# A change to a kernel

A Trainium2 kernel in raw Bass. Each change is traced through the code before it is run; then its result is given, and at the end why.

## The inputs

The reference program's inputs, by name, type and shape:

~~~text
x: float32 [2, 1024, 256]
ctx_1024: float32 [2, 154, 256]
mask_BxS2_bf1: bool [2, 154]
mask_Bx1xSxS2_if1: int32 [2, 1, 1024, 154]
L0_attn_W_DKV: float32 [256, 64]
L0_attn_W_UK: float32 [64, 256]
L0_attn_W_UV: float32 [64, 256]
L0_attn_W_UQ: float32 [256, 256]
L0_attn_W_O: float32 [256, 256]
L0_xattn_gm: float32 [256]
L0_xattn_bm: float32 [256]
L0_xattn_gl: float32 [256]
L0_xattn_bl: float32 [256]
L0_xattn_Wq: float32 [256, 1024]
L0_xattn_Wk: float32 [256, 1024]
L0_xattn_Wv: float32 [256, 1024]
L0_xattn_Wo: float32 [1024, 256]
L0_ffn_router_w: float32 [256, 8]
L0_ffn_router_b: float32 [8]
L0_ffn_expert_w: float32 [8, 256, 256]
L0_ffn_expert_b: float32 [8, 256]
L1_attn_Wqkv: float32 [768, 256]
L1_attn_bqkv: float32 [768]
L1_attn_Wproj: float32 [256, 256]
L1_attn_bproj: float32 [256]
L1_xattn_Wq: float32 [256, 256]
L1_xattn_bq: float32 [256]
L1_xattn_Wk: float32 [256, 256]
L1_xattn_bk: float32 [256]
L1_xattn_Wv: float32 [256, 256]
L1_xattn_bv: float32 [256]
L1_xattn_Wo: float32 [256, 256]
L1_xattn_bo: float32 [256]
L1_ffn_w_gate: int32 [768, 256]
L1_ffn_w_up: int32 [768, 256]
L1_ffn_w_down: int32 [256, 768]
L2_attn_in_proj_w: float32 [256, 1024]
L2_attn_conv_w: float32 [512, 4]
L2_attn_conv_b: float32 [512]
L2_attn_x_proj_w: float32 [512, 48]
L2_attn_dt_proj_w: float32 [16, 512]
L2_attn_dt_proj_b: float32 [512]
L2_attn_A_log: float32 [512, 16]
L2_attn_D: float32 [512]
L2_attn_out_proj_w: float32 [512, 256]
L2_attn_ln_g: float32 [256]
L2_attn_ln_b: float32 [256]
L2_attn_ff_w1: float32 [256, 1024]
L2_attn_ff_b1: float32 [1024]
L2_attn_ff_w2: float32 [1024, 256]
L2_attn_ff_b2: float32 [256]
L2_xattn_w_sim: float32 [768]
L2_xattn_b_sim: float32 [1]
L2_xattn_W_qv: float32 [1024, 256]
L2_xattn_b_qv: float32 [256]
L2_ffn_ln1_w: float32 [256]
L2_ffn_ln2_w: float32 [256]
L2_ffn_wq: float32 [256, 256]
L2_ffn_wk: float32 [256, 256]
L2_ffn_wv: float32 [256, 256]
L2_ffn_wo: float32 [256, 256]
L2_ffn_gate_w: float32 [8, 256]
L2_ffn_w1: float32 [8, 512, 256]
L2_ffn_w2: float32 [8, 256, 512]
L2_ffn_w3: float32 [8, 512, 256]
L3_attn_W_DQ: float32 [128, 16]
L3_attn_W_UQ: float32 [16, 128]
L3_attn_W_DKV: float32 [256, 16]
L3_attn_W_UKV: float32 [32, 256]
L3_attn_W_QR: float32 [64, 16]
L3_attn_W_KR: float32 [64, 16]
L3_attn_W_O: float32 [16, 16]
L3_attn_q_norm_w: float32 [16]
L3_attn_k_norm_w: float32 [16]
L3_xattn_Wq: float32 [256, 256]
L3_xattn_Wk: float32 [256, 256]
L3_xattn_Wv: float32 [256, 256]
L3_xattn_Wo: float32 [256, 256]
L3_xattn_bo: float32 [256]
L3_ffn_wq: float32 [256, 256]
L3_ffn_bq: float32 [256]
L3_ffn_wk: float32 [256, 256]
L3_ffn_bk: float32 [256]
L3_ffn_wv: float32 [256, 256]
L3_ffn_bv: float32 [256]
L3_ffn_wo: float32 [256, 256]
L3_ffn_bo: float32 [256]
L3_ffn_ln1_g: float32 [256]
L3_ffn_ln1_b: float32 [256]
L3_ffn_ln2_g: float32 [256]
L3_ffn_ln2_b: float32 [256]
L3_ffn_wr: float32 [256, 8]
L3_ffn_w1: float32 [8, 256, 1024]
L3_ffn_b1: float32 [8, 1024]
L3_ffn_w2: float32 [8, 1024, 256]
L3_ffn_b2: float32 [8, 256]
~~~

## The kernel

This version passes the check below. Parts that the changes do not touch are left out, as marked.

~~~python
from contextlib import ExitStack
import numpy as np
import concourse.bass as bass
from concourse import mybir
F32 = mybir.dt.float32
BF16 = mybir.dt.bfloat16
I32 = mybir.dt.int32
U8 = mybir.dt.uint8
F32R = mybir.dt.float32r
ALU = mybir.AluOpType
ACT = mybir.ActivationFunctionType
AX = mybir.AxisListType
NEG = -1e30
S = 1024
NT = 16
KC = 154
# ... lines 17 to 29 left out
    def then_inc(self, mark, key):
        if self.inst is None:
            assert key not in mark.at, key
            mark.n += mark.unit
            mark.at[key] = mark.n
        else:
            self.inst.then_inc(mark.sem, mark.unit)
class Engine:
    def __init__(self, real, own):
        self.real, self.own, self.past = real, own, {}
    def wait_ge(self, mark, key):
        if self.real is not None and self.past.get(id(mark), 0) < mark.at[key]:
            self.past[id(mark)] = mark.at[key]
            self.real.wait_ge(mark.sem, mark.at[key])
# ... lines 44 to 51 left out
    def matmul(self, *a, **k):
        return Step(self.real and self.real.matmul(*a, **k))
    def transpose(self, *a, **k):
        return Step(self.real and self.real.transpose(*a, **k))
    def activation(self, *a, **k):
        return Step(self.real and self.real.activation(*a, **k))
    def tensor_tensor(self, *a, **k):
        return Step(self.real and self.real.tensor_tensor(*a, **k))
    def tensor_scalar(self, *a, **k):
        return Step(self.real and self.real.tensor_scalar(*a, **k))
# ... lines 62 to 65 left out
    def tensor_reduce(self, *a, **k):
        return Step(self.real and self.real.tensor_reduce(*a, **k))
    def tensor_copy(self, *a, **k):
        return Step(self.real and self.real.tensor_copy(*a, **k))
    def memset(self, *a, **k):
        return Step(self.real and self.real.memset(*a, **k))
    def reciprocal(self, *a, **k):
        return Step(self.real and self.real.reciprocal(*a, **k))
# ... lines 74 to 88 left out
    def take(self, dims, dt=F32, p0=0, p1=128):
        n = int(np.prod(dims))
        off = self.at
        self.at += n if dt in (F32, I32) else (n + 1) // 2
        assert self.at <= self.hi, (self.at, self.hi)
        return self.view(off, dims, dt, p0, p1)
# ... lines 95 to 104 left out
        self.PS = ctx.enter_context(nc.psum_tensor("PS", [128, 8, 512], F32))
        self.split_scratch = False
        self.mm = Mark(ctx.enter_context(nc.semaphore("s_pe_results")))
        self.av = Mark(ctx.enter_context(nc.semaphore("s_act_results")))
        self.vv = Mark(ctx.enter_context(nc.semaphore("s_dve_results")))
        self.gv = Mark(ctx.enter_context(nc.semaphore("s_pool_results")))
# ... lines 111 to 116 left out
        take = self.fixed.take
        self.X = take([NT, D])
        self.XNT = take([2, 2048])
        self.consts = take([840])
        c = self.consts
        self.ident, self.anti, self.rep16 = c[:, 0:128], c[:, 128:256], c[0:16, 256:384]
# ... lines 123 to 125 left out
        self.ctxT = take([2, 308])
        self.ones = take([128])
# ... lines 128 to 155 left out
    def act(self, e):
        pass
    def dve(self, e):
        pass
    def pool(self, e):
        pass
# ... lines 162 to 164 left out
    def __init__(self, K, heap, name, dt=F32):
# ... lines 166 to 174 left out
class Norm(Stage):
    def __init__(self, K, tag, src, xn, mul=None, add=None, eps=1e-5, twice=False, heap=None):
        self.K, self.tag, self.src, self.xn, self.mul, self.add, self.eps, self.twice = K, tag, src, xn, mul, add, eps, twice
# ... lines 178 to 181 left out
    def dve(self, e):
        vv, av, tag = self.K.vv, self.K.av, self.tag
        for r, (st, mv, sd, rs) in enumerate(self.st):
            src = self.src if r == 0 else self.xn
            def root(g):
                s_ = slice(4 * g, 4 * g + 4)
# ... lines 188 to 194 left out
            def scale(g):
                s_ = slice(4 * g, 4 * g + 4)
# ... lines 197 to 210 left out
    def act(self, e):
        vv, av, mm, tag = self.K.vv, self.K.av, self.K.mm, self.tag
        for r, (st, mv, sd, rs) in enumerate(self.st):
            for g in range(4):
                e.wait_ge(vv, (tag, r, "var", g))
                e.activation(sd[:, 4 * g:4 * g + 4], sd[:, 4 * g:4 * g + 4], ACT.Sqrt).then_inc(av, (tag, r, "sd", g))
        self.turned(e)
    def turned(self, e):
        K, tag = self.K, self.tag
        for k in range(4):
            for c in range(2):
                e.wait_ge(K.mm, (tag, "turn", k, c))
                dst, src = K.XNT[:, c, 512 * k:512 * k + 512], K.PS[:, 2 * k + c, :]
                if self.mul is None:
                    e.activation(dst, src, ACT.Copy).then_inc(K.av, (tag, "T", k, c))
                elif self.add is None:
                    e.activation(dst, src, ACT.Copy, scale=self.mul(c)).then_inc(K.av, (tag, "T", k, c))
                else:
                    e.activation(dst, src, ACT.Identity, scale=self.mul(c), bias=self.add(c)).then_inc(K.av, (tag, "T", k, c))
    def pe(self, e):
        K, tag = self.K, self.tag
# ... lines 232 to 241 left out
class Rms(Norm):
    def __init__(self, K, tag, src, xn, mul, eps):
        self.K, self.tag, self.src, self.xn, self.mul, self.add, self.eps = K, tag, src, xn, mul, None, eps
# ... lines 245 to 249 left out
    def act(self, e):
        K, tag = self.K, self.tag
# ... lines 252 to 258 left out
        for g in range(4):
            s_ = slice(4 * g, 4 * g + 4)
# ... lines 261 to 265 left out
    def dve(self, e):
        K, tag = self.K, self.tag
        def root(g):
            s_ = slice(4 * g, 4 * g + 4)
# ... lines 270 to 273 left out
        for g in range(4):
            s_ = slice(4 * g, 4 * g + 4)
# ... lines 276 to 282 left out
class Project(Stage):
    def __init__(self, K, tag, O, wo, dst):
        self.K, self.tag, self.O, self.wo, self.dst = K, tag, O, wo, dst
    def pe(self, e):
        K, tag = self.K, self.tag
        def turn(k):
            for c in range(2):
                bk = (2 * k + c) % 4
# ... lines 291 to 309 left out
    def act(self, e):
        K, tag = self.K, self.tag
        for k in range(4):
            for c in range(2):
                e.wait_ge(K.mm, (tag, "turn", k, c))
                e.activation(K.XNT[:, c, 512 * k:512 * k + 512], K.PS[:, (2 * k + c) % 4, :], ACT.Copy).then_inc(K.av, (tag, "T", k, c))
    def dve(self, e):
        K, tag = self.K, self.tag
# ... lines 318 to 323 left out
class AddBias(Stage):
    def __init__(self, K, tag, dst, bias, ready=None):
        self.K, self.tag, self.dst, self.bias, self.ready = K, tag, dst, bias, ready
    def pool(self, e):
        if self.ready is not None:
            e.wait_ge(self.ready, "all")
        for k in range(4):
            v = self.dst[:, 4 * k:4 * k + 4, :]
            e.tensor_tensor(v, v, bc(self.bias.unsqueeze(1), [128, 4, D]), ALU.add).then_inc(self.K.gv, (self.tag, k))
class Meet(Stage):
    def __init__(self, K, name):
        self.K, self.name = K, name
    def pe(self, e):
        e.meet(self.K.marks, self.name)
    act = dve = pool = sp = pe
class Attention(Stage):
# ... lines 340 to 342 left out
        self.K, self.tag, self.KV, self.causal = K, tag, KV, causal
# ... lines 344 to 357 left out
        self.nm = scr.take([4, 4])
        self.ri = scr.take([4, 4, 1])
# ... lines 360 to 390 left out
        for at, _, p in line:
# ... lines 392 to 397 left out
        self.use, self.by_use, self.turns = {}, [], {}
# ... lines 399 to 425 left out
        K, tag = self.K, self.tag
# ... lines 427 to 457 left out
        K = self.K
# ... lines 459 to 469 left out
    def pe_piece(self, e, p):
        K, tag, PS = self.K, self.tag, self.K.PS
# ... lines 472 to 477 left out
        elif p[0] == "turn":
            _, s, w, z = p
            rows = self.work[w][1]
            ST = self.ST[self.number(s, w) % 3]
# ... lines 482 to 522 left out
        _, u, i, half = p
# ... lines 524 to 532 left out
        K, tag, PS = self.K, self.tag, self.K.PS
# ... lines 534 to 554 left out
        K, tag = self.K, self.tag
# ... lines 556 to 580 left out
        K, tag, PS = self.K, self.tag, self.K.PS
# ... lines 582 to 629 left out
    def turned(self, p):
        _, s, w, z = p
        t, rows = self.work[w][0:2]
        dst = (self.qS if z == 0 else self.kS)[s % 2]
        pb = self.K.PS[:, self.bank(p), :].bitcast(BF16).rearrange("p (h n) -> p h n", h=8)
        return dst[0:QM, :, 128 * t:128 * t + rows], pb[0:QM, :, 0:rows]
# ... lines 636 to 640 left out
        K, tag, PS = self.K, self.tag, self.K.PS
# ... lines 642 to 659 left out
        K, tag = self.K, self.tag
# ... lines 661 to 665 left out
        K, tag = self.K, self.tag
        _, s, w = p
# ... lines 668 to 679 left out
        K, tag, PS = self.K, self.tag, self.K.PS
# ... lines 681 to 711 left out
                e.tensor_reduce(self.nm, m2, AX.X, ALU.max, negate=True).then_inc(K.vv, (tag, "nm", u))
            else:
                e.tensor_scalar(self.nm, m2[:, :, :, 0], -1.0, None, ALU.mult).then_inc(K.vv, (tag, "nm", u))
# ... lines 715 to 746 left out
    def fill(self, e):
        K, tag = self.K, self.tag
        zero = self.vE + self.ST + self.Mst
# ... lines 750 to 763 left out
        K, tag = self.K, self.tag
        if p[0] != "split":
            return
        _, s, w = p
# ... lines 768 to 796 left out
    def pool(self, e):
        for p in self.first:
            self.pool_piece(e, p)
        for pieces in self.slots:
            for p in pieces:
                self.pool_piece(e, p)
# ... lines 803 to 805 left out
    def pool(self, e):
        self.att.fill(e)
# ... lines 808 to 813 left out
    def act(self, e):
        if "act" in self.engines:
            e.wait_ge(self.load, "all")
# ... lines 817 to 819 left out
    def pool(self, e):
        if "pool" in self.engines:
            e.wait_ge(self.load, "all")
# ... lines 823 to 832 left out
        self.K = K
        self.c, self.x, self.t = K.load("d_const"), K.load("d_x"), K.load("d_ctx")
    def sp(self, e):
        K = self.K
# ... lines 837 to 842 left out
        K = self.K
# ... lines 844 to 853 left out
    def act(self, e):
        e.wait_ge(self.x, "all")
        e.wait_ge(self.t, "all")
    def pool(self, e):
        e.wait_ge(self.c, "all")
        e.wait_ge(self.x, "all")
        e.wait_ge(self.t, "all")
# ... lines 861 to 874 left out
        self.K, self.tag, self.dkv, self.ckv = K, tag, dkv, ckv
    def pe(self, e):
        K = self.K
# ... lines 878 to 881 left out
    def act(self, e):
        K = self.K
        for k in (0, 2):
            e.wait_ge(K.mm, (self.tag, k))
            e.activation(self.ckv[32 * k:32 * k + 64, 0:512], K.PS[0:64, k, :], ACT.Copy).then_inc(K.av, (self.tag, k))
    def dve(self, e):
        K = self.K
# ... lines 889 to 901 left out
        self.K, self.tag = K, tag
        take = K.scr.take
# ... lines 904 to 906 left out
        K = self.K
# ... lines 908 to 915 left out
        K = self.K
# ... lines 917 to 920 left out
        K, vv, tag = self.K, self.K.vv, self.tag
# ... lines 922 to 935 left out
        vv, key = self.K.vv, lambda k: (self.tag, what, k)
# ... lines 937 to 948 left out
        self.K, self.w = K, K.W[2]
# ... lines 950 to 956 left out
        take = K.scr.take
# ... lines 958 to 963 left out
        K, PS = self.K, self.K.PS
# ... lines 965 to 992 left out
    def act(self, e):
        K = self.K
        self.router.act_softmax(e)
        for k in range(4):
            e.wait_ge(K.mm, ("2 GT", k))
            if k >= 2:
                e.wait_ge(K.mm, ("2 bias", k - 2, 1))
            e.activation(self.GT[0:8, k % 2], K.PS[0:8, k % 2, :].rearrange("p (j n) -> p j n", j=4), ACT.Copy).then_inc(K.av, ("2 GT", k))
    def dve(self, e):
        K, X, G, PS = self.K, self.K.X, self.G, self.K.PS
# ... lines 1003 to 1029 left out
        self.K, self.w = K, K.W[3]
# ... lines 1031 to 1033 left out
        take = K.scr.take
# ... lines 1035 to 1045 left out
        K, PS = self.K, self.K.PS
# ... lines 1047 to 1058 left out
    def act(self, e):
        for i in range(8):
            e.wait_ge(self.K.vv, ("3 s-max", i))
            e.activation(self.ex[i % 2], self.sc[i % 2], ACT.Exp, scale=0.25).then_inc(self.K.av, ("3 exp", i))
    def dve(self, e):
        K, PS, vv = self.K, self.K.PS, self.K.vv
# ... lines 1065 to 1099 left out
    def pool(self, e):
        K = self.K
        for i in range(8):
            x = i % 2
            V = self.qk[x][:, :, 512:768]
            e.wait_ge(K.vv, ("3 p", i))
            for c in range(2):
                e.tensor_tensor(self.pr[x][:, 1, c].rearrange("p (h d) -> p h d", d=16), V[:, c].rearrange("p (h d) -> p h d", d=16),
                                bc(self.ex[x][:, 1, c].unsqueeze(2), [128, 16, 16]), ALU.mult).then_inc(K.gv, ("3 pv", i, c))
# ... lines 1109 to 1113 left out
    def __init__(self, K, name, n, heap=None):
# ... lines 1115 to 1117 left out
def stages_4(K):
    w = K.W[4]
    row = Row(K, "pk4r", 1024)
    att = Attention(K, "a4", KC, False)
    att.wq = segments_of(w.to[:, 0:1536])
    att.bias = row.to[:, 0:768].rearrange("p (s n) -> p s n", s=2)
# ... lines 1124 to 1126 left out
class Dequant(Stage):
    def __init__(self, K, w):
        self.K, self.w = K, w
    def dve(self, e):
        wf = self.w.to.bitcast(F32)
        e.wait_ge(self.w.ready, "all")
        for k in (0, 2):
            s_ = slice(1536 * k, 1536 * k + 1536)
            e.tensor_scalar(wf[:, s_], self.w.to[:, s_], 1.0 / 127.0, None, ALU.mult).then_inc(self.K.vv, ("dequant", k))
    def pool(self, e):
        s_ = slice(1536, 3072)
        e.wait_ge(self.w.ready, "all")
        e.tensor_scalar(self.w.to.bitcast(F32)[:, s_], self.w.to[:, s_], 1.0 / 127.0, None, ALU.mult).then_inc(self.K.gv, ("dequant", 1))
class Swiglu(Stage):
    def __init__(self, K, tag, nf, wg, wu, wd):
        self.K, self.tag, self.nf, self.wg, self.wu, self.wd = K, tag, nf, wg, wu, wd
# ... lines 1143 to 1145 left out
        K, tag, PS, nf = self.K, self.tag, self.K.PS, self.nf
# ... lines 1147 to 1171 left out
    def act(self, e):
        K, tag = self.K, self.tag
        for n in range(4 * self.nf):
            y = n % self.nf % 2
            e.wait_ge(K.mm, (tag, "up", n, 0))
            if n >= 2:
                e.wait_ge(K.vv, (tag, "h", *divmod(n - 2, self.nf)))
            e.activation(self.sg[y], K.PS[:, 2 * y, :], ACT.Silu).then_inc(K.av, (tag, "silu", n))
    def dve(self, e):
        K, tag, X, nf = self.K, self.tag, self.K.X, self.nf
# ... lines 1182 to 1207 left out
class CrossNorm(Stage):
    def __init__(self, K, big):
        self.K, self.big = K, big
        self.ct = K.view(big.ct_at, [4, D])
        take = K.scr.take
# ... lines 1213 to 1215 left out
    def act(self, e):
        K, g = self.K, self.big
        e.wait_ge(K.vv, "1 ctx var")
        e.activation(self.sd, self.sd, ACT.Sqrt).then_inc(K.av, "1 ctx sd")
        for i in range(4):
            b, z = i // 2, i % 2
            rows = 128 if z == 0 else 26
            e.wait_ge(K.mm, ("1 ctx", i))
            for c in range(2):
                k0 = KC * b + 128 * z
                e.activation(g.fT[:, c, k0:k0 + rows], K.PS[:, i, 128 * c:128 * c + rows], ACT.Identity, scale=g.g[:, 2, c:c + 1],
                             bias=g.g[:, 3, c:c + 1]).then_inc(K.av, ("1 ctx", i, c))
    def dve(self, e):
        K, g, ct = self.K, self.big, self.ct
# ... lines 1230 to 1249 left out
        K = self.K
# ... lines 1251 to 1258 left out
        self.K, self.big = K, big
        self.ct, self.mk8, self.ready = ctx.ct, ctx.mk8, ctx.ready
    def sp(self, e):
        K, ctx = self.K, self.K.ins["ctx"]
# ... lines 1263 to 1268 left out
        K, g = self.K, self.big
# ... lines 1270 to 1287 left out
class BigCross(Stage):
# ... lines 1289 to 1293 left out
        self.K = K
# ... lines 1295 to 1307 left out
        take = K.scr.take
# ... lines 1309 to 1321 left out
        self.nm = take([2, 8])
# ... lines 1323 to 1355 left out
        self.banks, self.before = {}, {}
# ... lines 1357 to 1386 left out
    def earlier(self, pr, d, n=1):
# ... lines 1388 to 1390 left out
        K = self.K
# ... lines 1392 to 1407 left out
        K, PS = self.K, self.K.PS
# ... lines 1409 to 1451 left out
        K, PS = self.K, self.K.PS
        _, pr, i = p
# ... lines 1454 to 1471 left out
        K, PS = self.K, self.K.PS
# ... lines 1473 to 1483 left out
        K = self.K
# ... lines 1485 to 1500 left out
        K = self.K
# ... lines 1502 to 1522 left out
        K = self.K
# ... lines 1524 to 1559 left out
        K, PS = self.K, self.K.PS
# ... lines 1561 to 1575 left out
    def dve_piece(self, e, p):
        K, PS, X = self.K, self.K.PS, self.K.X
# ... lines 1578 to 1596 left out
        elif p[0] == "fin1":
# ... lines 1598 to 1605 left out
            nm = self.nm.rearrange("p j q -> p q j")
# ... lines 1607 to 1617 left out
        K = self.K
# ... lines 1619 to 1632 left out
        K = self.K
# ... lines 1634 to 1637 left out
        K = self.K
# ... lines 1639 to 1671 left out
        K = self.K
# ... lines 1673 to 1686 left out
    K.split_scratch = True
    K.scr.at = LOW + RRW
# ... lines 1689 to 1691 left out
    K.scr.at = big.xn_at
    xn = K.scr.take([NT, D])
    K.scr.at = end
    norm = Norm(K, "n1", K.X, xn, mul=lambda c: big.g[:, 0, c:c + 1], add=lambda c: big.g[:, 1, c:c + 1], twice=True)
    K.split_scratch = False
    both = ("pe", "act", "dve", "pool")
    return [Wait(K.W[1][0].ready, both), Wait(K.W[1][1].ready, both), BigRows(K, big, ctx), norm, Meet(K, "n1"), ctx, Meet(K, "ctx1"), big]
class Mamba(Stage):
    passes = 4
    def __init__(self, K):
        self.K = K
# ... lines 1703 to 1715 left out
        take = K.scr.take
# ... lines 1717 to 1744 left out
        K, b = self.K, sq % 2
# ... lines 1746 to 1750 left out
        K, PS = self.K, self.K.PS
# ... lines 1752 to 1759 left out
        K, PS = self.K, self.K.PS
# ... lines 1761 to 1785 left out
        K = self.K
# ... lines 1787 to 1792 left out
        K = self.K
# ... lines 1794 to 1801 left out
        K = self.K
# ... lines 1803 to 1818 left out
        K = self.K
# ... lines 1820 to 1829 left out
        K = self.K
# ... lines 1831 to 1839 left out
        K, PS = self.K, self.K.PS
# ... lines 1841 to 1864 left out
        K = self.K
# ... lines 1866 to 1879 left out
        K = self.K
# ... lines 1881 to 1905 left out
    def act_before(self, e, sq):
        K, PS = self.K, self.K.PS
        for c in range(4):
# ... lines 1909 to 1913 left out
            for half in range(2):
                e.wait_ge(K.mm, ("6 xp", sq, c, half))
                e.activation(self.xp[x][:, 3 + 512 * half:515 + 512 * half], PS[:, 2 * x + half, :], ACT.Copy).then_inc(K.av, ("6 xp", sq, c, half))
# ... lines 1917 to 1919 left out
    def act_delta(self, e, sq):
        K, PS = self.K, self.K.PS
        for half in range(2):
            e.wait_ge(K.mm, ("6 dbc", sq, half))
            e.activation(self.dbl[0:16, self.half(half)], PS[0:16, 4 + half, :], ACT.Copy).then_inc(K.av, ("6 dbl", sq, half))
        e.wait_ge(K.mm, ("6 BT", sq))
        e.activation(self.BT.rearrange("p t n -> p (t n)"), PS[:, 6, 0:128], ACT.Copy).then_inc(K.av, ("6 BT", sq))
        for half in range(2):
            for c in range(4):
                e.wait_ge(K.mm, ("6 dt", sq, half, c))
                e.activation(self.de[:, c, self.half(half)], PS[:, c, :], ACT.Abs, bias=self.dtb[:, c:c + 1]).then_inc(K.av, ("6 abs", sq, half, c))
        for half in range(2):
            d = self.de[:, :, self.half(half)]
            e.wait_ge(K.av, ("6 abs", sq, half, 3))
            e.activation(d, d, ACT.Exp, scale=-1.0).then_inc(K.av, ("6 exp", sq, half))
        for half in range(2):
            d = self.de[:, :, self.half(half)]
            e.wait_ge(K.av, ("6 exp", sq, half))
            e.activation(d, d, ACT.Ln, bias=K.ones[:, 0:1]).then_inc(K.av, ("6 ln", sq, half))
    def act_turned(self, e, sq, half):
        K = self.K
        for tb in range(4 * half, 4 * half + 4):
            e.wait_ge(K.mm, ("6 duT", sq, tb))
            e.activation(self.duT[:, tb, 0:256], K.PS[:, (tb + 4) % 8, 0:256], ACT.Copy).then_inc(K.av, ("6 duT", sq, tb))
    def act_spread(self, e, sq, k):
        K = self.K
# ... lines 1946 to 1958 left out
        for c in range(4):
            t = e.activation(self.dA[x][:, c, :], self.de[:, c, self.half(half)], ACT.Exp, scale=self.An[:, c, n:n + 1])
        t.then_inc(K.av, ("6 dA", sq, k))
        e.wait_ge(K.mm, ("6 C", sq, k))
        e.activation(self.Cs[k % 3], K.PS[:, 7, :], ACT.Copy).then_inc(K.av, ("6 C", sq, k))
    def act_gate(self, e, sq, half):
        K = self.K
# ... lines 1966 to 1969 left out
    def act_out(self, e, sq, tiles):
        K = self.K
        for i in tiles:
# ... lines 1973 to 1975 left out
            e.activation(self.MO[:, 8 * (sq % 2) + i, :] if sq < 2 else self.tmp[i % 2], K.PS[:, 4 + i % 2, 0:256],
                         ACT.Copy).then_inc(K.av, ("6 out", sq, i))
    def act_flip(self, e):
        K = self.K
# ... lines 1980 to 1983 left out
        for k in range(4):
            for c in range(2):
                e.wait_ge(K.mm, ("6 z", 1, 1, 3))
                e.wait_ge(K.mm, ("6 flip", "turn", k, c))
                e.activation(K.XNT[:, c, 512 * k:512 * k + 512], K.PS[:, 4 + (2 * k + c) % 4, :], ACT.Copy).then_inc(K.av, ("6 flip", "T", k, c))
    def act(self, e):
        K = self.K
        e.activation(self.An, self.alog, ACT.Exp).then_inc(K.av, "6 A")
        self.act_before(e, 0)
        self.act_delta(e, 0)
        for sq in range(self.passes):
# ... lines 1995 to 1999 left out
            for k in range(32):
                if k < 16:
                    for g in range(2):
                        c2 = slice(2 * g, 2 * g + 2)
                        e.wait_ge(K.vv, ("6 h", sq, k, 2 * g + 1))
                        e.activation(self.hl[:, k, c2], self.h[k % 2][:, c2, 511], ACT.Copy).then_inc(K.av, ("6 last", sq, k, g))
# ... lines 2006 to 2018 left out
        K, cw = self.K, self.cw
# ... lines 2020 to 2032 left out
    def dve_parts(self, e, sq):
        K, bcs, rbc, mid = self.K, self.bcs, self.rbc, self.mid
        for half in range(2):
            s_ = self.half(half)
# ... lines 2037 to 2040 left out
            e.tensor_copy(bcs[0:32, s_], src).then_inc(K.vv, ("6 b hi", sq, half))
            e.wait_ge(K.vv, ("6 b hi", sq, half))
            e.tensor_tensor(rbc[0:32, 0:512], src, bcs[0:32, s_], ALU.subtract).then_inc(K.vv, ("6 b rest", sq, half))
            e.wait_ge(K.vv, ("6 b rest", sq, half))
            e.tensor_copy(bcs[32:64, s_], rbc[0:32, 0:512]).then_inc(K.vv, ("6 b mid", sq, half))
            e.tensor_copy(mid[0:32, 0:512], rbc[0:32, 0:512]).then_inc(K.vv, ("6 b mid2", sq, half))
            e.wait_ge(K.vv, ("6 b mid2", sq, half))
            e.tensor_tensor(bcs[64:96, s_], rbc[0:32, 0:512], mid[0:32, 0:512], ALU.subtract).then_inc(K.vv, ("6 bcs", sq, half))
    def dve_delta(self, e, sq):
        K = self.K
# ... lines 2051 to 2057 left out
        K = self.K
# ... lines 2059 to 2064 left out
    def dve_du(self, e, sq, half):
        K, s_ = self.K, self.half(half)
# ... lines 2067 to 2070 left out
        e.tensor_tensor(self.du[:, :, s_], self.de[:, :, s_], self.u[:, :, s_], ALU.mult).then_inc(K.vv, ("6 du", sq, half))
    def dve_y(self, e, sq, half):
        K, s_ = self.K, self.half(half)
        for c in range(4):
            e.wait_ge(K.mm, ("6 y", sq, 16 * half + 15, c // 2))
            e.scalar_tensor_tensor(out=self.du[:, c, s_], in0=self.u[:, c, s_], scalar=self.Dc[:, c:c + 1], in1=K.PS[:, c, :], op0=ALU.mult,
                                   op1=ALU.add).then_inc(K.vv, ("6 y", sq, half, c))
    def dve_gated(self, e, sq):
        K = self.K
# ... lines 2080 to 2085 left out
    def dve_out(self, e, sq, tiles, own):
        K = self.K
        b = sq % 2
        def turned(i):
            o = self.MO[:, 8 * b + 7 - i, :]
            e.wait_ge(K.mm, ("6 turn", sq, i))
            e.tensor_tensor(o, o, K.PS[:, 6 + i % 2, 0:256], ALU.add).then_inc(K.vv, ("6 turned", sq, i))
        for i in tiles:
# ... lines 2094 to 2098 left out
            if sq >= 2 and i > tiles[0]:
                turned(i - 1)
        if sq >= 2:
            turned(tiles[-1])
    def dve_dB(self, e, sq, k, c):
        K = self.K
        bank = K.PS[:, 4 + (4 * k + c) % 3, :]
# ... lines 2106 to 2130 left out
    def dve(self, e):
        K = self.K
        for k in range(3):
            e.tensor_copy(self.eye3[32 * k:32 * k + 32, :], K.ident[0:32, 0:32]).then_inc(K.vv, ("6 eye", k))
# ... lines 2135 to 2155 left out
    def pool(self, e):
        K = self.K
        for sq in range(self.passes):
            e.meet(K.marks, ("6 pass", sq))
            for k in range(32):
                for g in range(2):
                    v = self.h[k % 2][:, 2 * g:2 * g + 2, :]
                    e.wait_ge(K.vv, ("6 h", sq, k, 2 * g + 1))
                    if k < 16:
                        e.wait_ge(K.av, ("6 last", sq, k, g))
                    e.wait_ge(K.av, ("6 C", sq, k))
                    e.tensor_tensor(v, v, bc(self.Cs[k % 3].unsqueeze(1), [128, 2, 512]), ALU.mult).then_inc(K.gv, ("6 hC", sq, k, g))
class Gelu(Stage):
# ... lines 2169 to 2171 left out
    def pe(self, e):
# ... lines 2173 to 2185 left out
        for k in range(4):
            for f in range(nf):
# ... lines 2188 to 2190 left out
                for c in range(2):
                    t = e.matmul(PS[:, n % 4, :], self.w1(f, c), K.XNT[:, c, 512 * k:512 * k + 512], start=c == 0, stop=c == 1)
# ... lines 2193 to 2196 left out
    def act(self, e):
        K, tag, nf = self.K, self.tag, self.nf
        for n in range(4 * nf):
            k, f = divmod(n, nf)
            if k >= 2:
                e.wait_ge(K.mm, (tag, "down", k - 2, 1))
            e.wait_ge(K.mm, (tag, "up", n))
            e.activation(self.hT[k % 2][:, f, :], K.PS[:, n % 4, :], ACT.Gelu, bias=self.b1[:, f:f + 1]).then_inc(K.av, (tag, "h", n))
# ... lines 2205 to 2211 left out
def stages_6(K):
# ... lines 2213 to 2218 left out
    xn = K.scr.take([NT, D])
    fw2 = wb.to.rearrange("p (c n) -> p c n", c=8)
    norm = Norm(K, "n6b", m.MO, xn, mul=lambda c: m.lg[:, c:c + 1], add=lambda c: m.lb[:, c:c + 1])
    ffn = Gelu(K, "ffn6", 8, lambda f, c: m.fw1[:, c, 128 * f:128 * f + 128], lambda f: fw2[:, f, :], m.fb1)
    every_ = ("pe", "act", "dve", "pool")
    return [first, Wait(w.ready, every_), Wait(wb.ready, every_), Meet(K, "n6"), m, Meet(K, "6 scan"), norm, Meet(K, "n6b"),
            AddBias(K, "bias6", K.X, m.fb2), Meet(K, "bias6"), ffn]
class Fused(Stage):
    def __init__(self, K):
        self.K = K
        self.w = K.W[7]
        w = self.w.to
        self.wq = w[:, 0:2048].rearrange("p (k n) -> p k n", k=8)
        self.ws = w[:, 2048:2054].rearrange("p (z c) -> p z c", z=3)
        take = K.scr.take
        self.row = take([260])
        self.ct = take([4, D])
        self.ready = K.load("d_p7")
        self.XN = take([NT, D])
        self.HQ = take([NT, D])
        self.hqT = take([2, 2048])
        self.prod = take([2, 2048])
# ... lines 2241 to 2322 stand in the diff
        for b in range(2):
            for c in range(2):
                e.scalar_tensor_tensor(out=self.w4[:, b, c, :], in0=self.wq[:, 6 + c, :], scalar=self.hc[:, b, c:c + 1], in1=self.wq[:, c, :],
                                       op0=ALU.mult, op1=ALU.add).then_inc(vv, ("7 w4", b, c))
    def pool(self, e):
# ... lines 2328 to 2333 stand in the diff
    def sp(self, e):
        K, f = self.K, self.f
        e.dma_start(f.row[:, 0:257], K.ins["pk7r"]).then_inc(f.ready, "row")
        e.wait_ge(K.gv, "7 zero ct")
        for b in range(2):
            e.dma_start(f.ct[:, 2 * b, :], K.ins["ctx"][b, 0:128, :]).then_inc(f.ready, (b, 0))
            e.dma_start(f.ct[0:26, 2 * b + 1, :], K.ins["ctx"][b, 128:154, :]).then_inc(f.ready, (b, 1) if b == 0 else "all")
    def pool(self, e):
# ... lines 2342 to 2392 stand in the diff
        take = K.scr.take
        self.loc = [take([8, NT]) for _ in range(2)]
        self.tot = [take([8, NT + 1]) for _ in range(2)]
        self.of = [take([8, NT + 1]) for _ in range(2)]
        self.on = take([NT + 1])
        self.count = self.of[1][:, :, NT]
    def pe(self, e, chosen):
        K = self.K
        for z in range(2):
            f = self.ohs[z].rearrange("p i e -> p (i e)")
            e.wait_ge(K.vv, chosen)
            e.matmul(K.PS[:, 2 * z + 1, 0:128], K.upper, f, start=True, stop=True).then_inc(K.mm, (self.tag, "within", z))
            e.matmul(K.PS[:, 2 * z + 2, 0:128], K.ones, f, start=True, stop=True).then_inc(K.mm, (self.tag, "tiles", z))
    def dve(self, e):
        K, tag, vv = self.K, self.tag, self.K.vv
        for z in range(2):
            e.memset(self.tot[z], 0.0).then_inc(vv, (tag, "zero", z))
        e.memset(self.on, 1.0).then_inc(vv, (tag, "on"))
        for z in range(2):
            e.wait_ge(K.mm, (tag, "tiles", z))
            e.wait_ge(vv, (tag, "on"))
            e.tensor_copy(self.tot[z][:, :, 1:NT + 1], K.PS[:, 2 * z + 2, 0:128].rearrange("p (i e) -> p e i", e=8)).then_inc(vv, (tag, "tot", z))
# ... lines 2415 to 2429 left out
class Rows:
    def __init__(self, K, tag, there, bound, back, back_bound):
        self.K, self.tag, self.there, self.bound, self.back, self.back_bound = K, tag, there, bound, back, back_bound
# ... lines 2433 to 2443 left out
    def pool_home(self, e, yz, idx):
        for z in range(2):
            for k in range(4):
                for i in range(4 * k, 4 * k + 4):
                    e.indirect_dma_start(yz[z][:, i, :], None, self.back, bass.IndirectOffsetOnAxis(idx[:, z, i:i + 1], 0),
# ... lines 2449 to 2466 left out
    def pool(self, e):
        for k in (1, 3):
            v = self.K.X[:, 4 * k:4 * k + 4, :]
            e.tensor_tensor(v, v, self.H[:, 4 * k:4 * k + 4, :], ALU.add).then_inc(self.K.gv, (self.tag, k))
# ... lines 2471 to 2473 left out
    def pool(self, e):
        e.memset(self.zt, 0.0).then_inc(self.K.gv, (self.rows.tag, "zt"))
# ... lines 2476 to 2478 left out
class TopTwo(Stage):
# ... lines 2480 to 2545 left out
    def pe(self, e):
# ... lines 2547 to 2551 left out
        def turn_x(j):
            bk = 4 + j % 2
# ... lines 2554 to 2558 left out
            for c in range(2):
                for i in range(2):
                    t = e.transpose(PS[:, bk, 256 * c + 128 * i:256 * c + 128 * i + 128], self.XE[j % 2][:, i, 128 * c:128 * c + 128], K.ident)
# ... lines 2562 to 2573 left out
        for j in range(self.blocks):
# ... lines 2575 to 2577 left out
            for f in range(4):
                bk = nb % 4
                if nb >= 4:
                    e.wait_ge(K.vv, ("8 h", *divmod(nb - 4, 4)))
                for z in range(2):
                    w = rg[:, 1024 * z:1024 * z + 1024].rearrange("p (c n) -> p c n", c=2)
                    for c in range(2):
                        t = e.matmul(PS[:, bk, 256 * z:256 * z + 256], w[:, c, 128 * f:128 * f + 128], self.XT[j % 2][:, c, :], start=c == 0, stop=c == 1)
# ... lines 2586 to 2592 left out
    def act(self, e):
        K, PS = self.K, self.K.PS
        e.wait_ge(K.vv, "8 m2-m1")
        e.activation(self.g2[:, 1, :], self.g2[:, 1, :], ACT.Exp).then_inc(K.av, "8 gate exp")
        def out(j):
# ... lines 2598 to 2600 left out
            e.activation(self.Y[j % 2], PS[:, 6 + j % 2, :].rearrange("p (k c) -> p k c", k=2), ACT.Copy).then_inc(K.av, ("8 Y", j))
# ... lines 2602 to 2611 left out
    def dve(self, e):
# ... lines 2613 to 2624 left out
        e.tensor_reduce(self.tiles_, self.m3, AX.X, ALU.add).then_inc(vv, "8 tiles")
        e.wait_ge(vv, "8 tiles")
        e.tensor_tensor_scan(out=self.end, data0=K.ones[:, 0:8], data1=self.tiles_, initial=0.0, op0=ALU.mult, op1=ALU.add).then_inc(vv, "8 end")
# ... lines 2628 to 2631 left out
        e.tensor_reduce(self.wif, self.te, AX.X, ALU.add).then_inc(vv, "8 expert")
        e.wait_ge(vv, "8 expert")
        e.tensor_scalar(self.wif, self.wif, 7.0, 128.0, ALU.min, ALU.mult).then_inc(vv, "8 row")
        e.wait_ge(vv, "8 row")
# ... lines 2636 to 2638 left out
        for z, oh in enumerate((self.oh1, self.oh2)):
# ... lines 2640 to 2645 left out
            e.tensor_reduce(self.idf[:, z, :], self.tmp, AX.X, ALU.add).then_inc(vv, ("8 idf", z))
# ... lines 2647 to 2649 left out
        e.tensor_reduce(m1, r.l, AX.X, ALU.max).then_inc(vv, "8 m1")
        e.tensor_reduce(m2, self.lm, AX.X, ALU.max).then_inc(vv, "8 m2")
        e.wait_ge(vv, "8 m2")
        e.tensor_tensor(m2, m2, m1, ALU.subtract).then_inc(vv, "8 m2-m1")
        e.wait_ge(K.av, "8 gate exp")
        e.tensor_scalar(m1, m2, 1.0, None, ALU.add).then_inc(vv, "8 1+m2")
        e.wait_ge(vv, "8 1+m2")
        e.reciprocal(m1, m1).then_inc(vv, "8 g1")
# ... lines 2658 to 2660 left out
        def turned(j):
            bk = 4 + j % 2
            e.wait_ge(K.mm, ("8 XT", j))
            if j >= 2:
                e.wait_ge(K.mm, ("8 up", j - 2, 3))
            for c in range(2):
                e.tensor_scalar(self.XT[j % 2][:, c, :], PS[:, bk, 256 * c:256 * c + 256], self.l2[:, c:c + 1], None, ALU.mult).then_inc(vv, ("8 XT", j, c))
        turned(0)
        for j in range(self.blocks):
# ... lines 2670 to 2675 left out
            if j + 1 < self.blocks:
                turned(j + 1)
# ... lines 2678 to 2719 left out
class Ranks(Stage):
# ... lines 2721 to 2724 left out
    def pe(self, e):
# ... lines 2726 to 2731 left out
        e.matmul(PS[:, 1, 0:80], K.rep16, a.sm[0:16, :], start=True, stop=True).then_inc(K.mm, "9 spread")
# ... lines 2733 to 2740 left out
    def act(self, e):
        K, a = self.K, self.att
        for i in range(NT):
            if i >= 2:
                e.wait_ge(K.vv, ("9 rq", i - 2))
            e.wait_ge(K.mm, ("9 qk", i))
            e.activation(self.sq[i % 2], K.PS[:, 2 + i % 2, :].rearrange("p (s n) -> p s n", s=2), ACT.Square).then_inc(K.av, ("9 sq", i))
        e.wait_ge(K.vv, "9 mean")
        e.activation(self.sd, a.RQ.rearrange("p i s h -> p (i s h)"), ACT.Sqrt).then_inc(K.av, "9 sd")
    def dve(self, e):
        K, a, vv = self.K, self.att, self.K.vv
        e.tensor_copy(a.sm[0:16, 64:80], a.woT).then_inc(vv, "9 woT")
        e.wait_ge(K.mm, "9 products")
        e.tensor_copy(a.sm[0:16, 0:64], K.PS[0:16, 0, 0:64]).then_inc(vv, "9 small")
# ... lines 2755 to 2757 left out
        for i in range(NT):
            e.wait_ge(K.av, ("9 sq", i))
            e.tensor_reduce(a.RQ[:, i], self.sq[i % 2].rearrange("p s (h d) -> p s h d", d=16), AX.X, ALU.add).then_inc(vv, ("9 rq", i))
# ... lines 2761 to 2783 left out
    def act(self, e):
        K = self.K
        for k in range(4):
            for c in range(2):
                e.wait_ge(K.mm, ("9 OT", k, c))
                e.activation(K.XNT[:, c, 512 * k:512 * k + 512], K.PS[:, 2 * k + c, :], ACT.Copy).then_inc(K.av, ("9 OT", k, c))
# ... lines 2790 to 2795 left out
def stages_9(K):
    w = K.W[9]
    K.WA.clear()
    sm = K.WA.take([80])
# ... lines 2800 to 2844 left out
    def act(self, e):
        K = self.K
        for k in range(4):
            e.wait_ge(K.mm, ("10 mT", k, 0))
            e.activation(self.mT[:, 0, 512 * k:512 * k + 512], K.PS[:, 2 * k, 0:256].bitcast(BF16), ACT.Copy).then_inc(K.av, ("10 mT", k, 0))
def stages_10(K):
# ... lines 2851 to 2854 left out
    row = take([256])
# ... lines 2856 to 2863 left out
class Capacity(Stage):
# ... lines 2865 to 2916 left out
    def pool(self, e):
        K = self.K
        e.wait_ge(self.rows.zeroed, "all")
        for z in range(2):
            e.wait_ge(K.vv, ("11 idx", z))
            self.rows.pool_out(e, z, self.xn, self.idx[:, z, :])
        e.wait_ge(self.rows.out, "all")
        for z in range(2):
            e.memset(self.yz[z], 0.0).then_inc(K.gv, ("11 zero", z))
        for x in (6, 7):
            e.wait_ge(self.y_gone[x % 2], x)
        e.wait_ge(K.gv, ("11 zero", 1))
        self.rows.pool_home(e, self.yz, self.idx)
# ... lines 2930 to 2973 left out
    def act(self, e):
        K = self.K
        self.router.act_softmax(e)
        for x in range(8):
            e.wait_ge(self.w1_ready[x % 2], x)
            for f in range(1, 8, 2):
                if x >= 2:
                    e.wait_ge(K.mm, ("11 down", x - 2, 1))
                e.wait_ge(K.mm, ("11 up", x, f))
                e.activation(self.hT[x % 2][:, f, :], K.PS[:, f % 4, :], ACT.Relu, bias=self.ring[x % 2][:, 2048 + f:2049 + f]).then_inc(K.av, ("11 h", x, f))
    def dve(self, e):
# ... lines 2985 to 3035 left out
        def turned(x):
            for c in range(2):
                e.wait_ge(K.mm, ("11 XT", x, c))
                if x >= 4:
                    e.wait_ge(K.mm, ("11 up", x - 4, 7))
                e.tensor_scalar(K.XNT[:, c, 512 * (x % 4):512 * (x % 4) + 512], PS[:, 6 + c, :], self.lw[:, 2, c:c + 1], self.lw[:, 3, c:c + 1],
                                ALU.mult, ALU.add).then_inc(vv, ("11 XT", x, c))
# ... lines 3043 to 3073 left out
def stages_11(K):
# ... lines 3075 to 3079 left out
    row = Row(K, "pk11r", 1024, K.WA)
# ... lines 3081 to 3288 left out
~~~

## The check

Each version is built for the chip and then run in the instruction-level simulator with its race detector on. The run must end, and the outputs must be finite and agree with the reference within bounds. A version can fail by a data race, a semaphore race, a deadlock, NaN or inf, wrong values, a read of memory that it has not written, or a refusal by the build. The simulator fills memory that was never written with NaN and refuses most reads of bytes that still belong to an earlier tile.

## Change 1, to the kernel above

~~~diff
--- before.py
+++ after.py
@@ -2241,82 +2241,127 @@
         self.d3 = take([2, 308])
         self.rr = take([308])
         self.nm, self.sm, self.ri = take([NT]), take([NT]), take([NT])
-        self.Pm = [take([KC]) for _ in range(2)]
+        self.Pm = [take([256]) for _ in range(2)]
         self.PT = [take([2, 128]) for _ in range(2)]
-        self.ml, self.M, self.e_ = take([2]), take([2]), take([NT])
+        self.ml, self.M, self.e_, self.es = take([2]), take([2]), take([NT]), take([2])
         self.hc, self.sr = take([2, 2]), take([2])
         self.w4 = take([2, 2, D])
+    def turn_bank(self, n):
+        return (0, 1, 2, 3, 4, 7, 5, 6)[n]
     def pe(self, e):
         K, PS = self.K, self.K.PS
         for c in range(2):
-            t = e.matmul(PS[0:1, 0, 0:308], self.ws[:, 1, c:c + 1], K.ctxT[:, c, :], start=c == 0, stop=c == 1)
+            t = e.matmul(PS[0:1, 7, 0:308], self.ws[:, 1, c:c + 1], K.ctxT[:, c, :], start=c == 0, stop=c == 1)
         t.then_inc(K.mm, "7 row")
         e.wait_ge(K.vv, "7 row")
+        def scores(i):
+            b = i // 8
+            if i >= 3:
+                e.wait_ge(K.av, ("7 exp", i - 3))
+            for c in range(2):
+                e.matmul(PS[:, i % 3, 0:KC], K.XNT[:, c, 128 * i:128 * i + 128], self.d3[:, c, KC * b:KC * b + KC], start=c == 0, stop=False)
+            e.matmul(PS[:, i % 3, 0:KC], K.ones[0:1, 0:128], self.rr[0:1, KC * b:KC * b + KC], start=False, stop=True).then_inc(K.mm, ("7 s", i))
+        def values(i):
+            b, x = i // 8, i % 2
+            e.wait_ge(K.av, ("7 PT", i))
+            if i >= 2:
+                e.wait_ge(K.vv, ("7 HQ", i - 2))
+            e.matmul(PS[:, 5 + x, 0:256], self.PT[x][:, 0, :], self.ct[:, 2 * b, :], start=True, stop=False)
+            e.matmul(PS[:, 5 + x, 0:256], self.PT[x][:, 1, :], self.ct[:, 2 * b + 1, :], start=False, stop=True).then_inc(K.mm, ("7 HQ", i))
+        for i in range(3):
+            scores(i)
         for i in range(NT):
-            b, x = i // 8, i % 2
-            bk = 4 * x
-            if i >= 2:
-                e.wait_ge(K.av, ("7 exp", i - 2))
-            for c in range(2):
-                e.matmul(PS[:, bk, 0:KC], K.XNT[:, c, 128 * i:128 * i + 128], self.d3[:, c, KC * b:KC * b + KC], start=c == 0, stop=False)
-            e.matmul(PS[:, bk, 0:KC], K.ones[0:1, 0:128], self.rr[0:1, KC * b:KC * b + KC], start=False, stop=True).then_inc(K.mm, ("7 s", i))
+            x = i % 2
             e.wait_ge(K.av, ("7 exp", i))
             if i >= 2:
-                e.wait_ge(K.av, ("7 PT", i - 2, 1))
-            e.transpose(PS[:, bk + 1, 0:128], self.Pm[x][:, 0:128], K.ident)
-            e.transpose(PS[0:26, bk + 1, 128:256], self.Pm[x][:, 128:154], K.ident).then_inc(K.mm, ("7 PT", i))
-            e.wait_ge(K.av, ("7 PT", i, 1))
-            if i >= 2:
-                e.wait_ge(K.vv, ("7 HQ", i - 2))
-            e.matmul(PS[:, bk + 2, 0:256], self.PT[x][:, 0, :], self.ct[:, 2 * b, :], start=True, stop=False)
-            e.matmul(PS[:, bk + 2, 0:256], self.PT[x][:, 1, :], self.ct[:, 2 * b + 1, :], start=False, stop=True).then_inc(K.mm, ("7 HQ", i))
+                e.wait_ge(K.av, ("7 PT", i - 2))
+            for z in range(2):
+                t = e.transpose(PS[:, 3 + x, 128 * z:128 * z + 128], self.Pm[x][:, 128 * z:128 * z + 128], K.ident)
+            t.then_inc(K.mm, ("7 PT", i))
+            if i + 3 < NT:
+                scores(i + 3)
+            if i >= 1:
+                values(i - 1)
+        values(NT - 1)
+        for k in range(4):
+            for c in range(2):
+                n = 2 * k + c
+                for j in range(4):
+                    e.wait_ge(K.vv, ("7 HQ", 4 * k + j))
+                    t = e.transpose(PS[:, self.turn_bank(n), 128 * j:128 * j + 128], self.HQ[:, 4 * k + j, 128 * c:128 * c + 128], K.ident)
+                t.then_inc(K.mm, ("7 hqT", k, c))
+        e.wait_ge(K.av, ("7 hqT", 2, 1))
         e.wait_ge(K.av, ("7 e", 1))
         for b in range(2):
-            for c in range(3):
+            for c in range(2):
                 for k in range(8):
                     i = 8 * b + k
-                    t = e.matmul(PS[:, 3, 4 * b + c:4 * b + c + 1], self.XN[:, i, 128 * c:128 * c + 128] if c < 2 else K.ones, self.e_[:, i:i + 1],
-                                 start=k == 0, stop=k == 7)
-        t.then_inc(K.mm, "7 pooled")
+                    e.matmul(PS[:, 7, 4 * b + c:4 * b + c + 1], self.XN[:, i, 128 * c:128 * c + 128], self.e_[:, i:i + 1], start=k == 0, stop=k == 7)
+        e.wait_ge(K.vv, "7 es")
+        e.matmul(PS[:, 7, 8:10], K.ones, self.es, start=True, stop=True).then_inc(K.mm, "7 pooled")
     def act(self, e):
         K, PS = self.K, self.K.PS
+        def turned(i):
+            x = i % 2
+            e.wait_ge(K.mm, ("7 PT", i))
+            if i >= 2:
+                e.wait_ge(K.mm, ("7 HQ", i - 2))
+            e.activation(self.PT[x].rearrange("p z n -> p (z n)"), PS[:, 3 + x, 0:256], ACT.Copy).then_inc(K.av, ("7 PT", i))
         for i in range(NT):
             x = i % 2
-            bk = 4 * x
             if i >= 2:
                 e.wait_ge(K.mm, ("7 PT", i - 2))
             e.wait_ge(K.vv, ("7 max", i))
-            e.activation(self.Pm[x], PS[:, bk, 0:KC], ACT.Exp, bias=self.nm[:, i:i + 1], accum_out=self.sm[:, i:i + 1]).then_inc(K.av, ("7 exp", i))
-            e.wait_ge(K.mm, ("7 PT", i))
-            if i >= 2:
-                e.wait_ge(K.mm, ("7 HQ", i - 2))
-            e.activation(self.PT[x][:, 0, :], PS[:, bk + 1, 0:128], ACT.Copy).then_inc(K.av, ("7 PT", i, 0))
-            e.activation(self.PT[x][0:26, 1, :], PS[0:26, bk + 1, 128:256], ACT.Copy).then_inc(K.av, ("7 PT", i, 1))
+            e.activation(self.Pm[x][:, 0:KC], PS[:, i % 3, 0:KC], ACT.Exp, bias=self.nm[:, i:i + 1], accum_out=self.sm[:, i:i + 1]).then_inc(K.av, ("7 exp", i))
+            if i >= 1:
+                turned(i - 1)
+        turned(NT - 1)
+        def back(k):
+            for c in range(2):
+                e.wait_ge(K.mm, ("7 hqT", k, c))
+                e.activation(self.hqT[:, c, 512 * k:512 * k + 512], PS[:, self.turn_bank(2 * k + c), :], ACT.Copy).then_inc(K.av, ("7 hqT", k, c))
+        back(0)
         e.wait_ge(K.vv, "7 M")
         for b in range(2):
             e.activation(self.e_[:, 8 * b:8 * b + 8], self.nm[:, 8 * b:8 * b + 8], ACT.Exp, bias=self.M[:, b:b + 1], scale=-1.0).then_inc(K.av, ("7 e", b))
+        for k in range(1, 4):
+            back(k)
     def dve(self, e):
         K, PS, vv = self.K, self.K.PS, self.K.vv
         for c in range(2):
             e.tensor_scalar(self.d3[:, c, :], K.ctxT[:, c, :], self.ws[:, 2, c:c + 1], self.ws[:, 0, c:c + 1], ALU.mult, ALU.add).then_inc(vv, ("7 d3", c))
         e.wait_ge(K.mm, "7 row")
-        e.tensor_scalar(self.rr[0:1, :], PS[0:1, 0, 0:308], self.row[0:1, 256:257], None, ALU.add).then_inc(vv, "7 row")
-        for i in range(NT):
-            bk = 4 * (i % 2)
-            e.wait_ge(K.mm, ("7 s", i))
-            e.tensor_reduce(self.nm[:, i:i + 1], PS[:, bk, 0:KC], AX.X, ALU.max, negate=True).then_inc(vv, ("7 max", i))
+        e.tensor_scalar(self.rr[0:1, :], PS[0:1, 7, 0:308], self.row[0:1, 256:257], None, ALU.add).then_inc(vv, "7 row")
+        def divided(i):
             e.wait_ge(K.av, ("7 exp", i))
             e.reciprocal(self.ri[:, i:i + 1], self.sm[:, i:i + 1]).then_inc(vv, ("7 ri", i))
             e.wait_ge(vv, ("7 ri", i))
             e.wait_ge(K.mm, ("7 HQ", i))
-            e.tensor_scalar(self.HQ[:, i, :], PS[:, bk + 2, 0:256], self.ri[:, i:i + 1], None, ALU.mult).then_inc(vv, ("7 HQ", i))
-        e.wait_ge(vv, ("7 max", NT - 1))
-        e.tensor_reduce(self.ml, self.nm.rearrange("p (b t) -> p b t", b=2), AX.X, ALU.min, negate=True).then_inc(vv, "7 ml")
+            e.tensor_scalar(self.HQ[:, i, :], PS[:, 5 + i % 2, 0:256], self.ri[:, i:i + 1], None, ALU.mult).then_inc(vv, ("7 HQ", i))
+        for i in range(NT):
+            e.wait_ge(K.mm, ("7 s", i))
+            e.tensor_reduce(self.nm[:, i:i + 1], PS[:, i % 3, 0:KC], AX.X, ALU.max, negate=True).then_inc(vv, ("7 max", i))
+            if i == NT - 1:
+                e.wait_ge(vv, ("7 max", NT - 1))
+                e.tensor_reduce(self.ml, self.nm.rearrange("p (b t) -> p b t", b=2), AX.X, ALU.min, negate=True).then_inc(vv, "7 ml")
+            if i >= 2:
+                divided(i - 2)
+        divided(NT - 2)
+        divided(NT - 1)
         e.wait_ge(K.gv, "7 M")
         e.tensor_scalar(self.M, self.M, -1.0, None, ALU.mult).then_inc(vv, "7 M")
-        v = PS[:, 3, 0:8].rearrange("p (b c) -> p b c", b=2)
+        def product(k):
+            s_ = slice(512 * k, 512 * k + 512)
+            e.wait_ge(K.av, ("7 hqT", k, 1))
+            e.tensor_tensor(self.prod[:, 1, s_], K.XNT[:, 1, s_], self.hqT[:, 1, s_], ALU.mult).then_inc(vv, ("7 prod", k))
+        product(0)
+        e.wait_ge(K.av, ("7 e", 1))
+        e.tensor_reduce(self.es, self.e_.rearrange("p (b t) -> p b t", b=2), AX.X, ALU.add).then_inc(vv, "7 es")
+        for k in range(1, 4):
+            product(k)
+        v = PS[:, 7, 0:8].rearrange("p (b c) -> p b c", b=2)
         e.wait_ge(K.mm, "7 pooled")
-        e.reciprocal(self.sr, v[:, :, 2]).then_inc(vv, "7 sr")
+        e.reciprocal(self.sr, PS[:, 7, 8:10]).then_inc(vv, "7 sr")
         e.wait_ge(vv, "7 sr")
         e.tensor_tensor(self.hc, v[:, :, 0:2], bc(self.sr.unsqueeze(2), [128, 2, 2]), ALU.mult).then_inc(vv, "7 hc")
         e.wait_ge(vv, "7 hc")
@@ -2328,6 +2373,10 @@
         K = self.K
         e.wait_ge(K.vv, "7 ml")
         e.partition_all_reduce(self.M, self.ml, 128, bass.bass_isa.ReduceOp.max).then_inc(K.gv, "7 M")
+        for k in range(4):
+            s_ = slice(512 * k, 512 * k + 512)
+            e.wait_ge(K.av, ("7 hqT", k, 0))
+            e.tensor_tensor(self.prod[:, 0, s_], K.XNT[:, 0, s_], self.hqT[:, 0, s_], ALU.mult).then_inc(K.gv, ("7 prod", k))
 class FusedLoads(Stage):
     def __init__(self, K, fused):
         self.K, self.f = K, fused
@@ -2342,51 +2391,35 @@
         K, f = self.K, self.f
         e.memset(f.ct, 0.0).then_inc(K.gv, "7 zero ct")
         for x in range(2):
-            e.memset(f.PT[x], 0.0).then_inc(K.gv, ("7 zero PT", x))
+            e.memset(f.Pm[x], 0.0).then_inc(K.gv, ("7 zero Pm", x))
 class FusedOut(Stage):
     def __init__(self, K, fused):
         self.K, self.f = K, fused
     def pe(self, e):
         K, f, PS = self.K, self.f, self.K.PS
-        for k in range(4):
-            for c in range(2):
-                for j in range(4):
-                    t = e.transpose(PS[:, 2 * k + c, 128 * j:128 * j + 128], f.HQ[:, 4 * k + j, 128 * c:128 * c + 128], K.ident)
-                t.then_inc(K.mm, ("7 hqT", k, c))
-        e.wait_ge(K.gv, "7 prod")
-        e.wait_ge(K.vv, "7 prod")
         e.wait_ge(K.av, ("7 hqT", 3, 1))
         for n in range(8):
             b = n // 4
+            e.wait_ge(K.vv, ("7 w4", b, 1))
+            e.wait_ge(K.vv, ("7 prod", n // 2))
+            e.wait_ge(K.gv, ("7 prod", n // 2))
             for z in range(2):
                 i = 2 * n + z
                 for c in range(6):
                     lhs = (K.XNT, f.hqT, f.prod)[c // 2][:, c % 2, 128 * i:128 * i + 128]
                     t = e.matmul(PS[:, n, 256 * z:256 * z + 256], lhs, f.w4[:, b, c, :] if c < 2 else f.wq[:, c, :], start=c == 0, stop=c == 5)
             t.then_inc(K.mm, ("7 o", n))
-    def act(self, e):
-        K, f = self.K, self.f
-        for k in range(4):
-            for c in range(2):
-                e.wait_ge(K.mm, ("7 hqT", k, c))
-                e.activation(f.hqT[:, c, 512 * k:512 * k + 512], K.PS[:, 2 * k + c, :], ACT.Copy).then_inc(K.av, ("7 hqT", k, c))
     def dve(self, e):
-        K, f, X = self.K, self.f, self.K.X
-        e.wait_ge(K.av, ("7 hqT", 3, 1))
-        e.tensor_tensor(f.prod[:, 1, :], K.XNT[:, 1, :], f.hqT[:, 1, :], ALU.mult).then_inc(K.vv, "7 prod")
+        K, X = self.K, self.K.X
         for n in range(8):
             v = X[:, 2 * n:2 * n + 2, :]
             e.wait_ge(K.mm, ("7 o", n))
             e.tensor_tensor(v, K.PS[:, n, :].rearrange("p (k c) -> p k c", k=2), v, ALU.add).then_inc(K.vv, ("7 X", n))
-    def pool(self, e):
-        K, f = self.K, self.f
-        e.wait_ge(K.av, ("7 hqT", 3, 0))
-        e.tensor_tensor(f.prod[:, 0, :], K.XNT[:, 0, :], f.hqT[:, 0, :], ALU.mult).then_inc(K.gv, "7 prod")
 def stages_7(K):
     f = Fused(K)
     every_ = ("pe", "act", "dve", "pool")
     return [FusedLoads(K, f), Norm(K, "n7", K.X, f.XN), Wait(f.w.ready, every_), Wait(f.ready, every_), Meet(K, "n7"),
-            AddBias(K, "bias7", K.X, f.row[:, 0:256]), f, Meet(K, "7 heads"), FusedOut(K, f)]
+            AddBias(K, "bias7", K.X, f.row[:, 0:256]), f, FusedOut(K, f)]
 class Places:
     def __init__(self, K, tag, ohs):
         self.K, self.tag, self.ohs = K, tag, ohs
~~~

### Trace

1. The diff, hunk by hunk.
 - Buffers: `Pm` goes from 154 to 256 words twice, and `es` (2 words) is new. That is 2·102 + 2 = 206 words, or 824 bytes per partition.
 - `turn_bank` maps n = 0..7 to banks 0, 1, 2, 3, 4, 7, 5, 6.
 - PE in `Fused`: "7 row" moves to bank 7, scores to banks i%3, P transposes to 3+x, and values to 5+x. The hqT transposes move here, and pooled sums go to bank 7.
 - ACT: exp of i, then `turned(i-1)`; `back(k)` copies hqT; the "7 e" exps sit between `back(0)` and `back(1)`.
 - DVE: `divided` lags by two; new `es` reduce and four `product(k)`; `sr` reads bank 7 columns 8:10.
 - Pool: four "7 prod" pieces on c=0. `FusedLoads` zeroes Pm instead of PT.
 - `FusedOut`: act and pool parts are removed, PE waits per piece, and `Meet(K, "7 heads")` is removed.

2. Pm and PT contents. Is everything the second transpose reads written? Pool writes all 256 columns with `e.memset(f.Pm[x], 0.0)` before `Meet(K, "n7")`. The exp writes only `self.Pm[x][:, 0:KC]`. Columns 154:256 stay zero, so both 128×128 transposes read written data. Both halves of bank 3+x are written before ACT copies 0:256, and PT rows 26..127 of half 1 become zero. The matching `ct` rows are zeroed under "7 zero ct". This closes.

3. Score banks.
 - `scores(0..2)` write banks 0, 1, 2.
 - At loop i=0 PE waits exp 0, transposes into bank 3, then `scores(3)` writes bank 0 behind `e.wait_ge(K.av, ("7 exp", i - 3))`, which is exp 0.
 - Exp 0 itself waited for `("7 max", 0)`, so both readers of bank 0 are finished.
 - Middle trip i=7: `scores(10)` writes bank 1 after exp 7.
 - Last trip: `scores(15)` is issued at i=12 into bank 0 after exp 12.
 These all close.

4. Could the lagged pipeline deadlock?
 - PE i=2 needs exp 2, which needs max 2 and s 2, both early.
 - DVE then runs `divided(0)`, which needs HQ 0, issued by PE at i=1.
 - ACT `turned(1)` needs transpose 1 and allows `values(1)` at PE i=2.
 - Middle trip i=7: PE waits exp 7. DVE reaches max 7 after `divided(4)`, which needs HQ 4 from PE i=5.
 - ACT `turned(6)` needs transpose 6 and HQ 4.
 - End: `values(15)` needs PT 15, whose `turned(15)` needs transpose 15 and HQ 13, issued at PE i=14.
 No cycle is present.

5. P and value banks in the loop. The transpose of i writes bank 3+x after `e.wait_ge(K.av, ("7 PT", i - 2))`. `values(i)` writes bank 5+x after `e.wait_ge(K.vv, ("7 HQ", i - 2))`. The last waits are HQ 12 for `values(14)` in bank 5, and HQ 13 for `values(15)` in bank 6. Pm[x] reuse by exp i waits on mm transpose i-2, and PT[x] reuse waits on mm HQ i-2. The loop itself closes.

6. Reuse of banks by the hqT transposes: is each old reader finished?
 - n=0, 1, 2 take banks 0, 1, 2, last read by exps 15, 13, 14. PE waited exp 15 at i=15.
 - n=3, 4 take banks 3, 4, last read by the copies PT 14 and PT 15. PE waited for both inside `values(14)` and `values(15)`.
 - n=5 takes bank 7, last read by DVE for `rr`. PE waited vv "7 row".
 - n=6 takes bank 5. Its last content is `values(14)`, read by DVE in `divided(14)`: `e.tensor_scalar(self.HQ[:, i, :], PS[:, 5 + i % 2, 0:256], ...)`, marked `("7 HQ", 14)`.
 For n=6, k=3 and c=0. The code waits per j: `e.wait_ge(K.vv, ("7 HQ", 4 * k + j))`, then the transpose into `PS[:, self.turn_bank(n), 128 * j:128 * j + 128]`. j=0 waits only for HQ 12 and writes bank 5 columns 0:128. j=1 waits for HQ 13 and writes 128:256. The wait for HQ 14 comes only at j=2.

7. Does anything else order `divided(14)` before those two transposes?
 - PE's strongest earlier vv wait is HQ 13, in `values(15)`. The n=0..5 waits cover HQ 0..11 and add nothing.
 - In DVE order, vv rises by HQ 13, then ri 14, then HQ 14, so a count at HQ 13 is two increments short.
 - Through ACT: PE's last av waits are exp 15 and PT 15. Exp 15 waits max 15, which DVE issues before `divided(13)` and `divided(14)`. PT 15 waits mm transpose 15 and mm HQ 13. Neither follows `divided(14)`.
 - PE takes no Pool wait in `Fused` before these transposes.
 The DVE read of bank 5 columns 0:256 for tile 14 is therefore unordered with the PE writes to the same columns. The Trainium skill's PSUM page also says that a TensorE write and a VectorE read in one bank and quadrant at once is a collision; the hardware does not arbitrate. The 24 transposes before n=6 make overlap unlikely in time, but time is not an order: `divided(14)` may be delayed while vv already stands at HQ 13.

8. n=7 takes bank 6, read by `divided(15)`. By then n=6, j=3 waited HQ 15, so this one closes. The fault is limited to bank 5, j=0 and j=1.

9. Pooled sums in bank 7. `e.wait_ge(K.av, ("7 hqT", 2, 1))` covers ACT's read of n=5. The groups are sequential in separate columns, and completed columns keep their data when later start flags clear the bits. Columns 8:10 sum `es` over partitions through `K.ones`, with `es` behind vv "7 es" and `e_` behind av ("7 e", 1). The totals are the same sums as before.

10. Tail cycle check. ACT runs `back(0)`, waits vv "7 M", then does e and `back(1..3)`. DVE reaches "7 M" after `divided(15)` and gv "7 M". In `Fused`, Pool waits before its "7 M" only for vv "7 ml", issued by DVE at i=15 before `divided(13)`. `product(0)` needs `back(0)`; "7 es" needs e; pooled needs es and `back(2)`. No cycle is present.

11. Removed `Meet`. `FusedOut` PE waits av ("7 hqT", 3, 1), so ACT's reads of all turn banks are done. It waits `("7 w4", b, 1)`, which follows DVE's reads of bank 7 through "7 hc". X: Pool's bias adds come before its "7 prod" increments on the same mark; PE waits gv ("7 prod", n//2), then DVE waits mm ("7 o", n). The bias adds are ordered before DVE's update. prod columns for n lie in piece n//2: n=7 covers 1792:2048, inside piece 3. Pool works only on SBUF here. This closes.

12. Weighing. Values, zeros, legality and progress hold. The one open pair is the tile-14 DVE read of bank 5 against the first two transposes of n=6, with HQ 13 the strongest wait behind them. No NaN or deadlock precedes it. A detector that follows semaphore order should report it as a data race; it would escape only if judged by actual overlap in time.

Verdict before the run: it fails with a data race (chance of passing: 9 in 100).

### Result

The version failed with a data race.

~~~text
PsumBankConflict: PSUM bank conflict (core 0): PE WRITE(PS) and the earlier DVE READ(PS) both use PSUM bank 5, partitions 0-31, and nothing orders them: the earlier instruction is DVE instruction #3707 and engine PE is only synchronized with DVE instructions through #3705.
Prior Instruction I-45192 : DVE TensorScalarPtr wait:S[s_pe_results]>=3601 out=[dt.float32@SC_set+8964:[[32700, 128], [1, 256]]] in=[dt.float32@PS_set+2560:[[4096, 128], [1, 256]], dt.float32@SC_set+18638:[[32700, 128], [1, 1]]] op0=AluOpType.mult reverse0=False op1=AluOpType.bypass reverse1=False apply_transpose=False is_tensor_scalar_addr=False is_scalar_tensor_tensor=False is_tensor_tensor_scan=False negate_second_output=False  update:S[s_dve_results]++1
Current Instruction I-16166 :  PE Matmult out=[dt.float32@PS_set+2560:[[4096, 128], [1, 128]]] in=[dt.float32@AR_set+8192:[[20500, 128], [1, 128]], dt.float32@SC_set+8452:[[32700, 128], [1, 128]]] start_tensor_calc=True stop_tensor_calc=True is_transpose=True tile_size=(128, 128) tile_position=(0, 0) 
~~~

## Trying a fix

Steps 6 and 7 found this. DVE #3707 is `("7 HQ", 14)`, reading bank 5; PE's Matmult into columns 0:128 is n=6, j=0. PE is synchronized through #3705, `("7 HQ", 13)`; #3706 is ri 14. The wait with `4 * k + j` comes too late; the repair must put HQ 14 before the first bank write.

~~~diff
--- before.py
+++ after.py
@@ -2287,6 +2287,6 @@
             for c in range(2):
                 n = 2 * k + c
+                e.wait_ge(K.vv, ("7 HQ", 4 * k + 3))
                 for j in range(4):
-                    e.wait_ge(K.vv, ("7 HQ", 4 * k + j))
                     t = e.transpose(PS[:, self.turn_bank(n), 128 * j:128 * j + 128], self.HQ[:, 4 * k + j, 128 * c:128 * c + 128], K.ident)
                 t.then_inc(K.mm, ("7 hqT", k, c))
~~~

For k=3 the hoisted wait is HQ 15, which DVE increments after HQ 14, so both old readers of banks 5 and 6 precede the transposes. For every k it also covers the four HQ tiles read. HQ 15 needs only `values(15)`, issued by PE before this loop, so no cycle arises. No count or space total changes. The remaining risk is a later fault that this race hid, around bank 7 or the removed `Meet`; the printed waits order both. Chance of passing: 93 in 100.

The patched version passed the check.

The run confirms that the hoisted wait clears the message and that nothing hidden follows; it was not run on a chip. It cures the fault. For k below 3 `values(15)` already waited for HQ 13. At n=6 it asks HQ 15 where bank 5 needs HQ 14, giving up an overlap with `divided(15)`. The forecast's "needs only `values(15)`" is too narrow: `divided(15)` also waits for `("7 exp", 15)`, which already lies behind `values(15)` through PT 15, and for its own "7 ri". Neither waits for the hqT transposes, so the conclusion that there is no cycle holds.

## Why change 1 failed

The deciding rule, from the Trainium skill's PSUM page and the message, is that two engines on one bank and quadrant must be ordered. A chip does not arbitrate. If the accesses overlapped, it would raise PSUM_COLLISION and could return wrong data.

Before the change, the transposes stood in `FusedOut` behind `Meet(K, "7 heads")`, which calls `e.meet(K.marks, self.name)` on each engine. The body of `meet` is not printed; it likely ordered them.

The trace in hindsight. Steps 6 and 7 decided the verdict, and the message confirms step 7's "two increments short". The result settles step 12's doubt whether the detector judges by order or by overlap in time: it reports that "nothing orders them". Step 11, on the removed `Meet`, and the bank checks in steps 3, 5 and 9 fit the patched version, which keeps the lines they rest on. Step 8 rests on the wait for HQ 15 at n=6, j=3; the patch moves that wait before j=0, so bank 6 stays covered. Step 7 also dismissed Pool, which the printed lines of `Fused` support.

To carry over. When work is moved into reused PSUM banks or a stage barrier is removed, check that each new access is ordered after the earlier accesses by other engines to the same bank and quadrant. A wait for the transposed operand does not by itself show that the bank being overwritten is free.
